# A change to a kernel

A Trainium2 kernel in raw Bass. Each change is traced through the code before it is run; then its result is given, and at the end why.

## The inputs

From the reference program:

~~~python
kernel_name = 'mk_conv_seq_d2_conv_nchw256_e588f0'
~~~

The reference program's inputs, by name, type and shape:

~~~text
x: float32 [8, 256, 128, 128]
L0_conv_pw1_w: float32 [256, 256]
L0_conv_pw1_b: float32 [256]
L0_conv_fc1_w: float32 [512, 256]
L0_conv_fc1_b: float32 [512]
L0_conv_fc2_w: float32 [256, 512]
L0_conv_fc2_b: float32 [256]
L0_conv_off_w: float32 [6, 256]
L0_conv_off_b: float32 [6]
L0_conv_dw3: float32 [256, 1, 3, 3]
L0_conv_dw5: float32 [256, 1, 5, 5]
L0_conv_dw7: float32 [256, 1, 7, 7]
L0_conv_pw_w: float32 [256, 768]
L0_conv_pw_b: float32 [256]
L1_conv_w_in: float32 [16, 256]
L1_conv_w_out: float32 [256, 16]
~~~

## The kernel

This version passes the check below. Parts that the changes do not touch are left out, as marked.

~~~python
from contextlib import ExitStack
import numpy as np
import concourse.bass as bass
from concourse import mybir
F32 = mybir.dt.float32
F16 = mybir.dt.float16
ALU = mybir.AluOpType
ACT = mybir.ActivationFunctionType
AX = mybir.AxisListType
P = 128
B, C = 8, 256
KH = C // P
PIX = P * P
ROWS = 4
CHUNK = ROWS * P
NCH = P // ROWS
XSLOTS = 4
PAD = 3
YP = P + 2 * PAD
TAP_ROWS = [(0, 3), (-1, 3), (1, 3), (-2, 2), (2, 2), (-3, 1), (3, 1)]
TSLOTS = sum(k for _, k in TAP_ROWS)
TCOLS = TSLOTS * P
PERIOD = 8
VCH = 4
BL = 32
HALF = NCH // 2
CR = 4
NV = P // VCH
HID = 2 * C
M = 16
NBINS = 180
OUT3 = 3 * P
OHU = 16
NOH = P // OHU
PW_SCALE = 64.0
PW1_SCALE = 8.0
SATURATED = 16.63553
XQ = 3 * NCH
FD, FA = 37, 3
OFFSETS, SHIFTS = 24, 31
LP, LA, LD = 30, 22, 73
def build(nc, t):
    with ExitStack() as ctx:
        def sb(name, shape, dt=F32):
            return ctx.enter_context(nc.sbuf_tensor(name, shape, dt))
        def sem(name):
            return ctx.enter_context(nc.semaphore(name))
# ... lines 48 to 51 left out
        for name in names:
            src = t[name]
            k[name] = sb("k_" + name, list(src.shape), F16 if name == "band" else F32)
        bias_hl = sb("bias_hl", [BL + 1, CHUNK], F16)
        w1h = sb("w1h", [P, KH, C], F16)
        w1l = sb("w1l", [P, KH, C], F16)
        ones16 = sb("ones16", [P, P], F16)
        ones = sb("ones", [P, P])
        wo16 = sb("wo16", [3 * M, C], F16)
        wol = sb("wol", [3 * M, C], F16)
        zeros16 = sb("zeros16", [1, NBINS], F16)
        arena = sb("arena", [P, 2 * P * YP], F16)
        hT = [arena[:, i * P * YP:(i + 1) * P * YP].rearrange("p (c y) -> p c y", y=YP) for i in range(2)]
        work2 = sb("work2", [P, 2 * 2 * TCOLS + 4 * OUT3 * 2], F16)
        gst0 = 4 * TCOLS
        gst = [work2[:, gst0 + 2 * OUT3 * s:gst0 + 2 * OUT3 * (s + 1)].bitcast(F32) for s in range(4)]
        MP = M * P
        f1 = work2[:, 0:4 * MP].bitcast(F32).rearrange("p (m c) -> p m c", m=M)
        mag_a = work2[:, 0:2 * MP].bitcast(F32)
        mag_b = work2[:, 2 * MP:4 * MP].bitcast(F32)
        gn = work2[:, 0:8 * P].bitcast(F32).rearrange("p (i u) -> p i u", i=4)
        bins = work2[0:1, 4 * MP:4 * MP + 14 * (NBINS + 2)].bitcast(F32).rearrange("p (i b) -> p i b", i=7)
        b1row = work2[0:BL + 1, 0:2 * CHUNK].bitcast(F32)
        b1h = work2[0:BL + 1, 2 * CHUNK:3 * CHUNK]
        woT = work2[0:3 * M, 3 * CHUNK:3 * CHUNK + 2 * C].bitcast(F32)
        G = ROWS * OUT3
        work3 = sb("work3", [P, 8 * G], F16)
# ... lines 79 to 85 left out
        EARLY = P - 16
        assert t3 >= 2 * G and CR == 4
        FC = 2 * KH * HID
# ... lines 89 to 93 left out
        def temp(*shape):
            size = int(np.prod(shape))
            a = work5[:, at[0]:at[0] + 2 * size].bitcast(F32)
            at[0] += 2 * size
            return a.rearrange("p (a b) -> p a b", a=shape[0]) if len(shape) == 2 else a
# ... lines 99 to 111 left out
        yst = [sb(f"yst{s}", [P, KH, CHUNK]) for s in range(2)]
# ... lines 113 to 131 left out
        R = sb("R", [P, TSLOTS])
# ... lines 133 to 144 left out
        ps = [ctx.enter_context(nc.psum_tensor(f"ps{i}", [P, 512], F32)) for i in range(8)]
        g_dram = nc.dram_tensor("conv_out", [P, P, OUT3], F32, kind="Internal").ap()
        y_dram = nc.dram_tensor("block_out", [KH, P, PIX], F32, kind="Internal").ap()
        e_dram = nc.dram_tensor("enhanced", [2 * M, P, P], F16, kind="Internal").ap()
# ... lines 149 to 159 left out
        t_ready = sem("t_ready")
        conv_ready, conv_out = sem("conv_ready"), sem("conv_out")
        g_out = [sem(f"g_out{s}") for s in range(4)]
        g_in = [sem(f"g_in{s}") for s in range(2)]
        g_early = sem("g_early")
        gh_done, glo_done = sem("gh_done"), sem("glo_done")
        xb_done, pw_ready = sem("xb_done"), sem("pw_ready")
        y_out = [sem(f"y_out{s}") for s in range(2)]
        xp_ready, xp_out = sem("xp_ready"), sem("xp_out")
        oh_in = [sem(f"oh_in{i}") for i in range(2)]
        ms_done, hist_done = sem("ms_done"), sem("hist_done")
        fcw_in = sem("fcw_in")
        sum_step = sem("sum_step")
        l_pe, l_act, l_dve = sem("l_pe"), sem("l_act"), sem("l_dve")
        e_out, e_in = sem("e_out"), [sem(f"e_in{i}") for i in range(2)]
        mix_ready, mix_out = sem("mix_ready"), sem("mix_out")
        passed = {e: sem("passed_" + e) for e in ("sp", "pool", "act", "dve", "pe")}
        SETUP = 17
        CX, C2, CV, CS = XSLOTS, 2, 2 * VCH, 6
        XI = 16 * XQ // XSLOTS
        XI1 = 16 * NCH // XSLOTS
        YI = 16 * NCH
        J4 = NCH // 4
        VS = 3 * NV
        SS = 1 + 2 * NCH
        block = ctx.enter_context(nc.Block())
        @block.sync
        def _(sp):
            for name in names:
                sp.dma_start(k[name][:], t[name]).then_inc(consts_in, 16)
            sp.dma_start(b1row, t["b1row"]).then_inc(consts_in, 16)
            sp.dma_start(woT, t["woT"]).then_inc(consts_in, 16)
            def load_x(n, phase, j, s):
                sp.wait_ge(x_used, n * XQ + j * 4 + (phase * NCH + 1 + s))
                src = x_in_d[bass.ds(n, 1), :, :, bass.ds((j * 4 + s) * CHUNK, CHUNK)].rearrange("n h p x -> p (n h) x")
                sp.dma_start(xr[s][:], src).then_inc(x_in[s], 16)
            def phase_a(n, onehots):
                sp.wait_ge(pw_ready, n * NCH + C2)
                sp.sem_inc(passed["sp"], 1)
                sp.dma_start(fc1T, t["fc1T"]).then_inc(fcw_in, 16)
                sp.dma_start(fc2T, t["fc2T"]).then_inc(fcw_in, 16)
                with sp.Fori(0, J4 // 4) as jj:
                    for i in range(8):
                        load_x(n, 0, jj * 2 + i // 4, i % 4)
                        if onehots and i % 2 == 0:
                            load_onehot(n, jj, i // 2)
                with sp.Fori(J4 // 4, J4 // 2) as jj:
                    for i in range(8):
                        load_x(n, 0, jj * 2 + i // 4, i % 4)
                sp.wait_ge(hb_ready, n * NCH + (NCH + CX))
                sp.wait_ge(x_used, n * XQ + (CX + NCH))
                sp.sem_inc(passed["sp"], 1)
            def load_onehot(n, jj, i):
                sp.wait_ge(hist_done, (n - 1) * NOH + jj * 4 + (i + 1))
                sp.sem_inc(passed["sp"], 1)
                sp.dma_start(onehot[i % 2], t["onehot"][:, bass.ds((jj * 4 + i) * OHU, OHU), :]).then_inc(oh_in[i % 2], 16)
            def load_enhanced(j, i):
                px = bass.ds((j * 4 + 2 * i) * CHUNK, 2 * CHUNK)
                sp.dma_start(enh_in[i][0:2 * M, :], e_flat[:, px]).then_inc(e_in[i], 16)
                sp.dma_start(enh_in[i][2 * M:3 * M, :], e_flat[0:M, px]).then_inc(e_in[i], 16)
            def load_y(n, j, s):
                sp.wait_ge(x_used, n * XQ + j * 4 + (NCH + 1 + s))
                sp.sem_inc(passed["sp"], 1)
                sp.dma_start(xr[s][:], y_dram[:, :, bass.ds((j * 4 + s) * CHUNK, CHUNK)].rearrange("h p x -> p h x"))\
                    .then_inc(x_in[s], 16)
            def store_out(n, j, s):
                sp.wait_ge(x_used, n * XQ + j * 4 + (NCH + CX + 1 + s))
                sp.sem_inc(passed["sp"], 1)
                sp.dma_start(out_d[bass.ds(n - 1, 1), :, :, bass.ds((j * 4 + s) * CHUNK, CHUNK)]
                             .rearrange("n h p x -> p (n h) x"), yst[s % 2][:]).then_inc(y_out[s % 2], 16)
            def start_mix(n):
                for i in range(2):
                    sp.wait_ge(y_out[i], (n - 1) * YI + (YI // 2 + 16))
                    sp.sem_inc(passed["sp"], 1)
                for s in range(4):
# ... lines 235 to 237 left out
                sp.sem_inc(passed["sp"], 1)
# ... lines 239 to 241 left out
                sp.sem_inc(passed["sp"], 1)
                for i in range(2):
                    load_enhanced(0, i)
            def mix_group(n, j, s, more):
                store_out(n, j, s)
                if more:
                    load_y(n, j + 1, s)
                    if s % 2:
                        sp.wait_ge(mix_ready, (n - 1) * NCH + j * 4 + (s + 1))
                        sp.sem_inc(passed["sp"], 1)
                        load_enhanced(j + 1, s // 2)
            def conv_group(n, j, g):
                for s in range(4):
                    sp.wait_ge(conv_out, n * P + j * 16 + (4 * g + s + 1 + CR))
                    sp.dma_start(g_dram[bass.ds(j * 16 + (4 * g + s), 1)].rearrange("c y f -> (c y) f"), gst[s])\
                        .then_inc(g_out[s], 16)
            def phase_c(n, mix):
                if mix:
                    start_mix(n)
                with sp.Fori(0, J4 - 1) as j:
                    for g in range(4):
                        conv_group(n, j, g)
                        if mix:
                            mix_group(n, j, g, True)
                for g in range(4):
                    conv_group(n, J4 - 1, g)
                    if mix:
                        mix_group(n, J4 - 1, g, False)
                    if g == 1:
                        for s in range(4):
                            sp.wait_ge(g_out[s], n * (16 * P // 4) + 16 * (EARLY // 4 + 1))
                            sp.sem_inc(passed["sp"], 1)
                        sp.dma_start(gl[0].rearrange("p (y f) -> p y f", y=ROWS)[0:EARLY], g_dram[0:EARLY, 0:ROWS, :])\
                            .then_inc(g_early, 16)
            def phase_d(n):
                for s in range(4):
                    sp.wait_ge(g_out[s], n * (16 * P // 4) + 16 * (P // 4 + 1))
                sp.wait_ge(x_used, n * XQ + (CX + 2 * NCH))
                sp.sem_inc(passed["sp"], 1)
                def load_d(j, s):
                    load_g(j, s)
                    load_x(n, 2, j, s)
                def load_g(j, s):
                    sp.wait_ge(glo_done, n * NCH + j * 4 + (s + 1))
                    sp.sem_inc(passed["sp"], 1)
                    sp.dma_start(gl[s % 2].rearrange("p (y f) -> p y f", y=ROWS),
                                 g_dram[:, bass.ds((j * 4 + s) * ROWS, ROWS), :]).then_inc(g_in[s % 2], 16)
                def store_y(j, s):
                    sp.wait_ge(x_used, n * XQ + j * 4 + (s + 1 + 2 * NCH + CX))
                    sp.sem_inc(passed["sp"], 1)
                    sp.dma_start(y_dram[:, :, bass.ds((j * 4 + s) * CHUNK, CHUNK)].rearrange("h p x -> p h x"),
                                 yst[s % 2][:]).then_inc(y_out[s % 2], 16)
                sp.dma_start(gl[0].rearrange("p (y f) -> p y f", y=ROWS)[EARLY:P], g_dram[EARLY:P, 0:ROWS, :])\
                    .then_inc(g_in[0], 16)
                load_g(0, 1)
                load_x(n, 2, 0, 0)
                load_x(n, 2, 0, 1)
                with sp.Fori(0, J4 - 1) as j:
                    for s in range(4):
                        load_d(j + (s + 2) // 4, (s + 2) % 4)
                        store_y(j, s)
                for s in range(4):
                    if s < 2:
                        load_d(J4 - 1, s + 2)
                    store_y(J4 - 1, s)
            e_flat = e_dram.rearrange("m y x -> m (y x)")
            phase_a(0, False)
            for s in range(XSLOTS):
                sp.sem_inc(x_in[s], XI1)
            phase_c(0, False)
            phase_d(0)
            with sp.Fori(1, B) as n:
                phase_a(n, True)
                phase_c(n, True)
                phase_d(n)
            with sp.Fori(0, NOH // 4) as jj:
                for i in range(4):
# ... lines 319 to 325 left out
            for g in range(4):
                mix_group(B, J4 - 1, g, False)
            for s in range(2):
                sp.wait_ge(y_out[s], 16 + B * YI)
        @block.gpsimd
        def _(pool):
            PL = nc.gpsimd
            pool.sem_inc(glo_done, C2)
            pool.sem_inc(v_step, CS)
            for h in range(2):
                PL.memset(hT[h][:, :, 0:PAD], 0.0).then_inc(setup, 1)
                PL.memset(hT[h][:, :, PAD + P:YP], 0.0).then_inc(setup, 1)
            def phase_a(n):
                pool.wait_ge(fc_pe, n * 5 + 1)
                pool.sem_inc(passed["pool"], 1)
                PL.memset(relu_lo[:, :], 0.0).then_inc(sum_step, 1)
                with pool.Fori(0, NCH) as c:
                    for h in range(2):
                        if h == 0:
                            pool.wait_ge(hi_done, n * NCH + (c + 1))
                        else:
                            pool.wait_ge(lo_done, n * NCH + (c + 1 + C2))
                        pool.sem_inc(passed["pool"], 1)
                        pool.wait_ge(sum_step, n * SS + c * 2 + (1 + h))
                        PL.tensor_tensor(relu_lo[:, :].rearrange("p (y c) -> p y c", y=ROWS),
                                         relu_lo[:, :].rearrange("p (y c) -> p y c", y=ROWS),
                                         hT[h][:, :, bass.ds(c * ROWS + PAD, ROWS)].rearrange("p c y -> p y c"), ALU.add)\
                            .then_inc(sum_step, 1)
            def load_taps(n, c, i):
                pool.wait_ge(v_step, n * VS + c * 6 + (3 * i + 1))
                pool.sem_inc(passed["pool"], 1)
                pool.dma_start(vbase[i][:], t["taps"][:, bass.ds((c * 2 + i) * VCH, VCH), :, :]).then_inc(v_in[i], 16)
            def split_taps(n, c, i, more=True):
                step = n * VS + c * 6 + 3 * i
                if more:
                    load_taps(n, c + i, 1 - i)
                pool.wait_ge(v_in[i], n * (16 * NV // 2) + c * 16 + 16)
                pool.wait_ge(v_step, step + CS)
                pool.sem_inc(passed["pool"], 1)
                PL.tensor_tensor(vsum[:], vbase[i][:], shifts[:].unsqueeze(1).to_broadcast([P, VCH, TSLOTS, PERIOD]),
                                 ALU.add).then_inc(v_step, 1)
                pool.wait_ge(t_ready, n * P + c * (2 * VCH) + (i * VCH + CV - VCH))
                pool.wait_ge(v_step, step + CS + 1)
                pool.sem_inc(passed["pool"], 1)
                PL.tensor_copy(vhl[i][0][:], vsum[:]).then_inc(v_step, 1)
                pool.wait_ge(v_step, step + CS + 2)
                PL.tensor_tensor(vhl[i][1][:], vsum[:], vhl[i][0][:], ALU.subtract).then_inc(v_step, 1)
            def add_block(n, j, s):
                pool.wait_ge(mix_out, (n - 1) * NCH + j * 4 + (s + 1 + C2))
                pool.wait_ge(x_in[s], n * XI + j * 16 + (XI1 + 16))
                PL.tensor_tensor(yst[s % 2][:], yst[s % 2][:], xr[s][:], ALU.add).then_inc(x_used, 1)
            def phase_c(n, mix):
                load_taps(n, 0, 0)
                pool.wait_ge(fc_dve, n * FD + SHIFTS)
                pool.sem_inc(passed["pool"], 1)
                split_taps(n, 0, 0)
                split_taps(n, 0, 1)
                with pool.Fori(0, J4 - 1) as j:
                    for i in range(2):
                        split_taps(n, j * 2 + (i + 1), 0)
                        split_taps(n, j * 2 + (i + 1), 1)
                        if mix:
                            add_block(n, j, 2 * i)
                            add_block(n, j, 2 * i + 1)
                split_taps(n, NV // 2 - 1, 0)
                split_taps(n, NV // 2 - 1, 1, more=False)
                if mix:
                    for s in range(4):
                        add_block(n, J4 - 1, s)
            def phase_d(n):
                with pool.Fori(0, J4) as j:
                    for s in range(4):
                        pool.wait_ge(gh_done, n * NCH + j * 4 + (s + 1))
                        PL.tensor_tensor(glo[s % 2], gl[s % 2], gh[s % 2], ALU.subtract).then_inc(glo_done, 1)
            phase_a(0)
            phase_c(0, False)
            phase_d(0)
            with pool.Fori(1, B) as n:
                phase_a(n)
                phase_c(n, True)
                phase_d(n)
            with pool.Fori(0, J4) as j:
                for s in range(4):
                    add_block(B, j, s)
        @block.scalar
        def _(act):
            S = nc.scalar
            for s in range(4):
                act.sem_inc(g_out[s], 16)
            for s in range(2):
                act.sem_inc(y_out[s], 16)
# ... lines 417 to 422 left out
            def flat(ap):
                return ap.rearrange("p m c -> p (m c)")
            def high_input(n, j, s):
                act.wait_ge(x_in[s], n * XI + j * 16 + 16)
                for h in range(KH):
                    ins = S.activation(xh[s % 2][:, h, :], xr[s][:, h, :], ACT.Identity,
                                       accum_out=xs[:, h, bass.ds(j * 4 + s, 1)])
                ins.then_inc(xh_done, 1)
            def relu_chunk(n, j, s):
                g = s % 2
# ... lines 433 to 440 left out
            def phase_a(n):
                with act.Fori(0, J4 - 1) as j:
                    for s in range(4):
                        relu_chunk(n, j, s)
                        high_input(n, j + (s + 2) // 4, (s + 2) % 4)
                for s in range(4):
                    relu_chunk(n, J4 - 1, s)
                    if s < 2:
                        high_input(n, J4 - 1, s + 2)
            def phase_b(n):
                act.wait_ge(fc_dve, n * FD + OFFSETS)
                S.activation(offt[:, :], off[:, :], ACT.Tanh).then_inc(fc_act, 1)
                act.wait_ge(fc_act, n * FA + 1)
                S.activation(th[:, 0:3], offt[:, 0:3], ACT.Tanh, scale=0.5).then_inc(fc_act, 1)
                S.activation(th[:, 3:6], offt[:, 3:6], ACT.Tanh).then_inc(fc_act, 1)
            def mix_group(n, j, g):
                act.wait_ge(mix_ready, (n - 1) * NCH + j * 4 + (g + 1))
                act.wait_ge(y_out[g % 2], (n - 1) * YI + j * 32 + (YI // 2 + 16 * (g // 2 + 1)))
                for h in range(KH):
                    ins = S.copy(yst[g % 2][:, h, :], ps[4 + 2 * (g % 2) + h][:, :])
                ins.then_inc(mix_out, 1)
            def phase_c(n, mix):
                with act.Fori(0, J4) as j:
                    for g in range(4):
                        for s in range(4):
                            act.wait_ge(conv_ready, n * P + j * 16 + (4 * g + s + 1 + CR))
                            act.wait_ge(g_out[s], n * (16 * P // 4) + j * 64 + 16 * (g + 1))
                            S.copy(gst[s], ps[s][:, 0:OUT3]).then_inc(conv_out, 1)
                        if mix:
                            mix_group(n, j, g)
            def phase_d(n):
                act.wait_ge(g_early, n * 16 + 16)
                act.sem_inc(passed["act"], 1)
                with act.Fori(0, J4) as j:
                    for s in range(4):
                        g = s % 2
                        act.wait_ge(g_in[g], n * (16 * NCH // 2) + j * 32 + 16 * (s // 2 + 1))
                        act.wait_ge(pw_ready, n * NCH + j * 4 + (s + 1))
                        S.copy(gh[g], gl[g]).then_inc(gh_done, 1)
                        act.wait_ge(x_in[s], n * XI + j * 16 + (2 * XI1 + 16))
                        for h in range(KH):
                            S.activation(xr[s][:, h, :], xr[s][:, h, :], ACT.Identity,
                                         bias=k["pwb"][:, h:h + 1]).then_inc(xb_done, 1)
            def phase_e1(n):
                for g in range(0, 8, 2):
                    act.wait_ge(l_pe, n * LP + (g + 1))
                    S.copy(flat(f1[:, 2 * g:2 * g + 2, :]), ps[g % 4][:, :]).then_inc(l_act, 1)
                for g in range(4):
                    act.wait_ge(l_pe, n * LP + (9 + 2 * g))
                    S.copy(flat(f2[:, 0, 4 * g:4 * g + 4, :]), ps[4 + g % 2][:, :]).then_inc(l_act, 1)
            def magnitudes(n):
                act.wait_ge(l_act, n * LA + 8)
                act.wait_ge(l_pe, n * LP + 16)
                S.activation(mag_a, flat(f2[:, 0, :, :]), ACT.Square).then_inc(l_act, 1)
                act.wait_ge(l_dve, n * LD + 10)
                S.activation(mag_b, mag_a, ACT.Sqrt).then_inc(l_act, 1)
            def columns_back(n, g):
                act.wait_ge(l_pe, n * LP + (19 + g))
                S.copy(flat(f1[:, 2 * g:2 * g + 2, :]), ps[g % 4][:, :]).then_inc(l_act, 1)
            def rows_back(n):
                for g in range(4):
                    act.wait_ge(l_pe, n * LP + (27 + g))
                    S.copy(flat(enh_hl[:, 0, 4 * g:4 * g + 4, :]), ps[4 + g % 3][:, :]).then_inc(l_act, 1)
            high_input(0, 0, 0)
            high_input(0, 0, 1)
            phase_a(0)
            phase_b(0)
            phase_c(0, False)
            phase_d(0)
            phase_e1(0)
            with act.Fori(1, B) as n:
                high_input(n, 0, 0)
                high_input(n, 0, 1)
                magnitudes(n - 1)
                phase_a(n)
                for g in range(5):
                    columns_back(n - 1, g)
                phase_b(n)
                for g in range(5, 8):
                    columns_back(n - 1, g)
                rows_back(n - 1)
                phase_c(n, True)
                phase_d(n)
                phase_e1(n)
            magnitudes(B - 1)
            for g in range(8):
                columns_back(B - 1, g)
# ... lines 528 to 532 left out
        def _(dve):
            V = nc.vector
# ... lines 535 to 543 left out
            dve.wait_ge(setup, SETUP - 7)
            V.tensor_scalar(b1h, b1row, PW1_SCALE, None, ALU.mult).then_inc(setup, 1)
            V.tensor_scalar(w1h[:, :, :], k["w1T"][:], PW1_SCALE, None, ALU.mult).then_inc(setup, 1)
            dve.wait_ge(setup, SETUP - 5)
            V.tensor_copy(bias_hl[0:1, :], b1h[0:1, :]).then_inc(setup, 1)
# ... lines 549 to 555 left out
            def flat(ap):
                return ap.rearrange("p m c -> p (m c)")
            def histogram_piece(n, jj, i):
                piece = magm[:, bass.ds((jj * 4 + i) * OHU, OHU)]
                dve.wait_ge(hist_done, n * NOH + jj * 4 + (i + 1))
                V.tensor_copy(ms[i % 2][:, :, 0], piece).then_inc(ms_done, 1)
                dve.wait_ge(ms_done, n * (2 * NOH) + jj * 8 + (2 * i + 1))
                V.tensor_tensor(ms[i % 2][:, :, 1], piece, ms[i % 2][:, :, 0], ALU.subtract).then_inc(ms_done, 1)
            def low_input(n, j, s):
                dve.wait_ge(xh_done, n * NCH + j * 4 + (s + 1))
                V.tensor_tensor(xl[s % 2], xr[s][:], xh[s % 2], ALU.subtract).then_inc(x_used, 1)
# ... lines 567 to 576 left out
            def phase_a(n, enhance):
                if not enhance:
                    with dve.Fori(0, J4 // 2 - 1) as jj:
                        for i in range(8):
                            chunk(n, jj, i)
                    for i in range(8):
                        chunk(n, J4 // 2 - 1, i, more=i < 6)
                    return
                with dve.Fori(0, NOH // 4) as jj:
                    for i in range(8):
                        if i % 2 == 0:
                            histogram_piece(n - 1, jj, i // 2)
                        chunk(n, jj, i)
                for c in range(NCH // 2, NCH):
                    chunk(n, c // 8, c % 8, more=c < NCH - 2)
                    if c == HALF:
                        histogram_out(n - 1)
                    if c == HALF + 2:
                        smooth(n - 1)
                    if c == HALF + 3:
                        find_peaks(n - 1)
                    if c == HALF + 4:
                        candidates(n - 1)
                    if c == HALF + 5:
                        take_largest(n - 1, 0)
                    if c == HALF + 6:
                        take_largest(n - 1, 1)
                    if c == HALF + 7:
                        single_peak(n - 1)
                    if c == HALF + 10:
                        near_peak(n - 1, 0)
                    if c == HALF + 11:
                        near_peak(n - 1, 1)
                    if c == HALF + 12:
                        gain_map(n - 1)
                    if c >= HALF + 12:
                        apply_gain(n - 1, c - HALF - 12)
            def phase_b(n):
                steps = [0]
                def step(ins):
                    steps[0] += 1
                    ins.then_inc(fc_dve, 1)
                def fc(ins):
                    step(ins)
                    dve.wait_ge(fc_dve, n * FD + steps[0])
                def fc_products(i):
                    dve.wait_ge(fc_pe, n * 5 + (i + 1))
# ... lines 624 to 633 left out
                assert steps[0] == 8, steps
                dve.wait_ge(ha_out, n * NCH + (NCH + C2))
                fc(V.tensor_reduce(g2[:, 1:2], relu_hi[:, :], AX.X, ALU.add))
                fc_products(3)
# ... lines 638 to 675 left out
            def phase_c(n):
                dve.sem_inc(passed["dve"], 1)
                with dve.Fori(0, NV // 2) as c:
                    for i in range(2):
                        dve.wait_ge(v_step, n * VS + c * 6 + (3 * i + CS + 3))
                        for ci in range(VCH):
                            u = ci % CR
                            dve.wait_ge(conv_ready, n * P + c * (2 * VCH) + (i * VCH + ci + 1))
                            for h in range(2):
                                ins = V.tensor_tensor(
                                    toep[u][h].rearrange("p (t a r) -> p t a r", t=TSLOTS, r=PERIOD),
                                    vhl[i][h][:, ci, :, :].unsqueeze(2).to_broadcast([P, TSLOTS, P // PERIOD, PERIOD]),
                                    k["band"][:].rearrange("p (a r) -> p a r", r=PERIOD).unsqueeze(1)
                                    .to_broadcast([P, TSLOTS, P // PERIOD, PERIOD]), ALU.mult)
                            ins.then_inc(t_ready, 1)
            def phase_d(n):
                def block_sum(j, s):
                    g = s % 2
                    dve.wait_ge(pw_ready, n * NCH + j * 4 + (s + 1 + C2))
                    dve.wait_ge(xb_done, n * (KH * NCH) + j * 8 + KH * (s + 1))
                    dve.wait_ge(y_out[g], n * YI + j * 32 + 16 * (s // 2 + 1))
                    dve.wait_ge(xp_ready, n * NCH + j * 4 + (s + 1))
                    for h in range(KH):
                        ins = V.scalar_tensor_tensor(out=yst[g][:, h, :], in0=ps[2 * g + h][:, :], scalar=1.0 / (PW1_SCALE * PW_SCALE),
                                                     in1=xr[s][:, h, :], op0=ALU.mult, op1=ALU.add)
                    ins.then_inc(x_used, 1)
                def project_out(j, s):
                    dve.wait_ge(xp_ready, n * NCH + j * 4 + (s + 1 + C2))
                    V.tensor_copy(xproj[:, :, bass.ds((j * 4 + s) * ROWS, ROWS)].rearrange("p m y -> p y m"),
                                  ps[4 + s % 2][:, 0:ROWS * M].rearrange("p (y m) -> p y m", y=ROWS)).then_inc(xp_out, 1)
                block_sum(0, 0)
                with dve.Fori(0, J4 - 1) as j:
                    for s in range(4):
                        block_sum(j + (s + 1) // 4, (s + 1) % 4)
                        project_out(j, s)
                for s in range(4):
                    if s < 3:
                        block_sum(J4 - 1, s + 1)
                    project_out(J4 - 1, s)
            done = [0]
            def st(n, ins):
                done[0] += 1
                ins.then_inc(l_dve, 1)
            def link(n, ins):
                st(n, ins)
                dve.wait_ge(l_dve, n * LD + done[0])
            def phase_e1(n):
                done[0] = 0
                for g in range(1, 8, 2):
                    dve.wait_ge(l_pe, n * LP + (g + 1))
                    st(n, V.tensor_copy(flat(f1[:, 2 * g:2 * g + 2, :]), ps[g % 4][:, :]))
                for g in range(4):
                    dve.wait_ge(l_pe, n * LP + (10 + 2 * g))
                    st(n, V.tensor_copy(flat(f2[:, 1, 4 * g:4 * g + 4, :]), ps[6 + g % 2][:, :]))
            def magnitudes(n):
                done[0] = 8
                dve.wait_ge(l_dve, n * LD + 8)
                dve.wait_ge(l_pe, n * LP + 16)
                link(n, V.tensor_tensor(mag_b, flat(f2[:, 1, :, :]), flat(f2[:, 1, :, :]), ALU.mult))
                dve.wait_ge(l_act, n * LA + 9)
                link(n, V.tensor_tensor(mag_a, mag_a, mag_b, ALU.add))
                dve.wait_ge(l_act, n * LA + 10)
                link(n, V.tensor_reduce(mag[:, :], mag_b.rearrange("p (m u) -> p u m", m=M), AX.X, ALU.add))
                link(n, V.tensor_tensor(magm[:, :], mag[:, :], k["high16"][:], ALU.mult))
                dve.sem_inc(passed["dve"], 1)
            N = NBINS
# ... lines 742 to 745 left out
            BIG = 1.0e30
            def histogram_out(n):
                done[0] = 12
                dve.wait_ge(hist_done, n * NOH + (NOH + C2))
                link(n, V.tensor_copy(h2[:, :], ps[4][0:2, 0:NBINS]))
            def smooth(n):
                dve.wait_ge(l_pe, n * LP + 17)
                link(n, V.tensor_copy(hp[:, 1:NBINS + 1], ps[5][0:1, 0:NBINS]))
                link(n, V.tensor_scalar(a_, hp[:, 0:N], 0.25, None, ALU.mult))
                link(n, V.scalar_tensor_tensor(out=b_, in0=hp[:, 1:N + 1], scalar=0.5, in1=a_, op0=ALU.mult, op1=ALU.add))
                link(n, V.scalar_tensor_tensor(out=es, in0=hp[:, 2:N + 2], scalar=0.25, in1=b_, op0=ALU.mult, op1=ALU.add))
                link(n, V.tensor_copy(e[:, 0:1], e[:, N:N + 1]))
                link(n, V.tensor_copy(e[:, N + 1:N + 2], e[:, 1:2]))
            def find_peaks(n):
                link(n, V.tensor_reduce(pc[:, 0:1], es, AX.X, ALU.add))
                link(n, V.tensor_scalar(pc[:, 1:2], pc[:, 0:1], 1.0 / N, None, ALU.mult))
                link(n, V.tensor_scalar(p1, es, pc[:, 1:2], None, ALU.is_gt))
                link(n, V.tensor_tensor(a_, es, e[:, 0:N], ALU.is_gt))
                link(n, V.tensor_tensor(b_, es, e[:, 2:N + 2], ALU.is_gt))
                link(n, V.tensor_tensor(p1, p1, a_, ALU.mult))
                link(n, V.tensor_tensor(p1, p1, b_, ALU.mult))
            def candidates(n):
                link(n, V.tensor_reduce(pc[:, 2:3], p1, AX.X, ALU.add))
                link(n, V.tensor_scalar(pc[:, 3:4], pc[:, 2:3], 0.5, None, ALU.is_lt))
                link(n, V.tensor_scalar(p1, p1, pc[:, 3:4], None, ALU.max))
                link(n, V.tensor_scalar(a_, p1, 1.0, BIG, ALU.subtract, ALU.mult))
                link(n, V.tensor_tensor(b_, p1, es, ALU.mult))
                link(n, V.tensor_tensor(msk, b_, a_, ALU.add))
# ... lines 774 to 783 left out
            def single_peak(n):
                link(n, V.tensor_scalar(pc[:, 10:11], pc[:, 2:3], 1.5, None, ALU.is_gt))
                link(n, V.tensor_scalar(pc[:, 11:12], pc[:, 10:11], -1.0, 1.0, ALU.mult, ALU.add))
                link(n, V.tensor_tensor(pc[:, 12:13], pc[:, 8:9], pc[:, 11:12], ALU.mult))
                link(n, V.scalar_tensor_tensor(out=pc[:, 9:10], in0=pc[:, 9:10], scalar=pc[:, 10:11], in1=pc[:, 12:13],
                                               op0=ALU.mult, op1=ALU.add))
                assert done[0] == 51, done
# ... lines 791 to 800 left out
            def gain_map(n):
                link(n, V.tensor_tensor(gn[:, 2, :], gn[:, 0, :], gn[:, 1, :], ALU.max))
                link(n, V.tensor_tensor(gn[:, 3, :], gn[:, 2, :], k["gain_d"][:], ALU.mult))
                link(n, V.tensor_tensor(gain[:, :], gn[:, 3, :], k["gain_lo"][:], ALU.add))
            def apply_gain(n, q):
                maps = f2[:, :, q * (M // 4):(q + 1) * (M // 4), :]
                st(n, V.tensor_tensor(maps, maps, gain[:, :].unsqueeze(1).unsqueeze(1).to_broadcast([P, 2, M // 4, P]),
                                      ALU.mult))
            def rows_back(n):
                assert done[0] == 69, done
                for g in range(4):
                    dve.wait_ge(l_act, n * LA + (19 + g))
                    st(n, V.tensor_tensor(flat(enh_hl[:, 1, 4 * g:4 * g + 4, :]), ps[4 + g % 3][:, :],
                                          flat(enh_hl[:, 0, 4 * g:4 * g + 4, :]), ALU.subtract))
                assert done[0] == LD, done
# ... lines 816 to 853 left out
        def _(pe):
            T = nc.tensor
# ... lines 856 to 862 left out
            def histogram_piece(n, jj, i):
                pe.wait_ge(ms_done, n * (2 * NOH) + jj * 8 + 2 * (i + 1))
                pe.wait_ge(oh_in[i % 2], n * (16 * NOH // 2) + jj * 32 + 16 * (i // 2 + 1))
                for u in range(OHU):
                    mm = T.matmul(ps[4][0:2, 0:NBINS], ms[i % 2][:, u, :], onehot[i % 2][:, u, :], start=False, stop=False,
                                  skip_group_check=True)
                mm.then_inc(hist_done, 1)
            def start_histogram():
                pe.sem_inc(passed["pe"], 1)
                T.matmul(ps[4][0:2, 0:NBINS], ones16[0:1, 0:2], zeros16[:, :], start=True, stop=False, skip_group_check=True)
            def chunk(n, jj, i):
# ... lines 874 to 882 left out
                for h in range(KH):
                    mm = T.matmul(ps[g][:, :], w1h[:, h, P:C], xl[g][:, h, :], start=False, stop=(h == KH - 1),
                                  skip_group_check=True)
                mm.then_inc(ha_ready, 1)
                pe.wait_ge(lo_done, n * NCH + jj * 8 + (i + 1))
                T.matmul(ps[2 + g][:, :], ones16[0:BL + 1, :], bias_hl[:, :], start=True, stop=False, skip_group_check=True)
                for r in range(ROWS):
                    for h in range(KH):
                        for part, w in ((xh, w1h), (xh, w1l), (xl, w1h)):
                            mm = T.matmul(ps[2 + g][:, r * P:(r + 1) * P], part[g][:, h, r * P:(r + 1) * P], w[:, h, 0:P],
                                          start=False, stop=(r == ROWS - 1 and h == KH - 1 and part is xl),
                                          skip_group_check=True)
                mm.then_inc(hb_ready, 1)
            def phase_a(n, enhance):
                if enhance:
                    for c in range(NCH):
                        chunk(n, c // 8, c % 8)
                        if c == 1:
                            pe.wait_ge(ms_done, (n - 1) * (2 * NOH) + 2)
                            start_histogram()
                        if c < HALF and c % 2:
                            histogram_piece(n - 1, c // 8, c % 8 // 2)
                        if c == HALF + 1:
                            histogram_sum(n - 1)
                        if c == HALF + 9:
                            spread_peaks(n - 1)
                else:
                    with pe.Fori(0, J4 // 2) as jj:
                        for i in range(8):
                            chunk(n, jj, i)
                pe.wait_ge(ha_out, n * NCH + (NCH + C2))
                pe.wait_ge(lo_done, n * NCH + (NCH + C2))
                pe.sem_inc(passed["pe"], 1)
            def relu_sums(n):
                pe.wait_ge(sum_step, n * SS + SS)
                pe.wait_ge(fc_dve, n * FD + 3)
                pe.sem_inc(passed["pe"], 1)
                for y in range(ROWS):
                    mm = T.matmul(ps[7][:, 6:7], relu_lo[:, y * P:(y + 1) * P], ones[:, 0:1], start=(y == 0), stop=(y == ROWS - 1))
                mm.then_inc(fc_pe, 1)
            def offset_products(n):
                pe.wait_ge(fc_dve, n * FD + 14)
                for h in range(KH):
                    mm = T.matmul(ps[7][:, 8:14], g2b[:, h, :], k["offT"][:, h, :], start=(h == 0), stop=(h == KH - 1))
                mm.then_inc(fc_pe, 1)
            def mean_products(n):
                pe.wait_ge(fc_dve, n * FD + 1)
                for o in range(KH):
                    for h in range(KH):
                        mm = T.matmul(ps[7][:, o:o + 1], k["w1T"][:, h, o * P:(o + 1) * P], xsum[:, h:h + 1],
                                      start=(h == 0), stop=(h == KH - 1))
                mm.then_inc(fc_pe, 1)
            def fc1_products(n):
                pe.wait_ge(fcw_in, n * 32 + 32)
                pe.wait_ge(fc_dve, n * FD + 2)
                for o in range(HID // P):
                    for h in range(KH):
                        mm = T.matmul(ps[7][:, KH + o:KH + o + 1], fc1T[:, h, o * P:(o + 1) * P], gap[:, h:h + 1],
                                      start=(h == 0), stop=(h == KH - 1))
                mm.then_inc(fc_pe, 1)
            def fc2_products(n):
                pe.wait_ge(fc_dve, n * FD + 10)
                for i in range(HID // P):
                    mm = T.matmul(ps[7][:, 2 * P:2 * P + C], hidb[:, i, :], fc2T[:, i, :], start=(i == 0), stop=(i == HID // P - 1))
                mm.then_inc(fc_pe, 1)
            def mix_group(n, j, g):
                i = g // 2
                pe.wait_ge(e_in[i], (n - 1) * (32 * J4) + j * 32 + 32)
                pe.wait_ge(mix_out, (n - 1) * NCH + j * 4 + (g + 1))
                for h in range(KH):
                    mm = T.matmul(ps[4 + 2 * (g % 2) + h][:, :], wol[:, h * P:(h + 1) * P],
                                  enh_in[i][:, (g % 2) * CHUNK:(g % 2 + 1) * CHUNK], start=True, stop=True)
                mm.then_inc(mix_ready, 1)
            def phase_c(n, mix):
                with pe.Fori(0, J4) as j:
                    for c in range(16):
                        u = c % CR
                        pe.wait_ge(t_ready, n * P + j * 16 + (c + 1 + CV))
                        pe.wait_ge(conv_out, n * P + j * 16 + (c + 1))
                        col = 0
                        for i, (dy, q) in enumerate(TAP_ROWS):
                            for hd, hw in ((0, 0), (0, 1), (1, 0)):
                                mm = T.matmul(ps[u][:, 0:q * P],
                                              hT[hd][:, bass.ds(j * 16 + c, 1), PAD + dy:PAD + dy + P].rearrange("p c y -> p (c y)"),
                                              toep[u][hw][:, col:col + q * P],
                                              start=(i == 0 and hd + hw == 0), stop=(i == len(TAP_ROWS) - 1 and hd == 1),
                                              skip_group_check=True)
                            col += q * P
                        mm.then_inc(conv_ready, 1)
                        if mix and c % 4 == 3:
                            mix_group(n, j, c // 4)
            def phase_d(n):
                def pointwise(j, s):
                    g = s % 2
                    pe.wait_ge(gh_done, n * NCH + j * 4 + (s + 1))
                    pe.wait_ge(x_used, n * XQ + j * 4 + (s + CX + 2 * NCH - 1))
                    parts = [a.rearrange("p (y q x) -> p q y x", y=ROWS, q=3) for a in (gh[g], glo[g])]
                    for i, (w, d) in enumerate(((pwh, 0), (pwl, 0), (pwh, 1))):
                        if d == 1:
                            pe.wait_ge(glo_done, n * NCH + j * 4 + (s + 1 + C2))
                            pe.sem_inc(passed["pe"], 1)
                        for h in range(KH):
                            for q in range(3):
                                mm = T.matmul(ps[2 * g + h][:, :], w[:, q, h * P:(h + 1) * P], parts[d][:, q, :, :],
                                              start=(i == 0 and q == 0), stop=(i == 2 and q == 2), skip_group_check=True)
                    mm.then_inc(pw_ready, 1)
                def project(j, s):
                    g = s % 2
                    pe.wait_ge(x_used, n * XQ + j * 4 + (s + 1 + CX + 2 * NCH))
                    pe.wait_ge(xp_out, n * NCH + j * 4 + (s + 1))
                    for r in range(ROWS):
                        for h in range(KH):
                            mm = T.matmul(ps[4 + g][:, r * M:(r + 1) * M], yst[g][:, h, r * P:(r + 1) * P], k["winT"][:, h, :],
                                          start=(h == 0), stop=(h == KH - 1))
                    mm.then_inc(xp_ready, 1)
                pe.wait_ge(fc_dve, n * FD + FD)
                pointwise(0, 0)
                with pe.Fori(0, J4 - 1) as j:
                    for s in range(4):
                        pointwise(j + (s + 1) // 4, (s + 1) % 4)
                        project(j, s)
                for s in range(4):
                    if s < 3:
                        pointwise(J4 - 1, s + 1)
                    project(J4 - 1, s)
            def phase_e1(n):
                pe.wait_ge(xp_out, n * NCH + (NCH + C2))
                for g in range(8):
                    if g >= 4:
                        pe.wait_ge(l_dve if g % 2 else l_act, n * (LD if g % 2 else LA) + ((g - 4) // 2 + 1))
                    for i in range(2):
                        mm = T.matmul(ps[g % 4][:, i * 2 * P:(i + 1) * 2 * P], xproj[:, 2 * g + i, :], k["dft_fwd"][:],
                                      start=True, stop=True)
                    mm.then_inc(l_pe, 1)
                pe.wait_ge(l_act, n * LA + 4)
                pe.wait_ge(l_dve, n * LD + 4)
                for g in range(4):
                    re, im = (f1[:, 4 * g:4 * g + 4, r * P:(r + 1) * P] for r in range(2))
                    if g >= 2:
                        pe.wait_ge(l_act, n * LA + (5 + g - 2))
                    T.matmul(ps[4 + g % 2][:, :], k["dft_c"][:], re, start=True, stop=False)
                    T.matmul(ps[4 + g % 2][:, :], k["dft_s"][:], im, start=False, stop=True).then_inc(l_pe, 1)
                    if g >= 2:
                        pe.wait_ge(l_dve, n * LD + (5 + g - 2))
                    T.matmul(ps[6 + g % 2][:, :], k["dft_c"][:], im, start=True, stop=False)
                    T.matmul(ps[6 + g % 2][:, :], k["dft_ns"][:], re, start=False, stop=True).then_inc(l_pe, 1)
            def histogram_sum(n):
                pe.wait_ge(l_dve, n * LD + 13)
                pe.sem_inc(passed["pe"], 1)
                T.matmul(ps[5][0:1, 0:NBINS], ones[0:2, 0:1], h2[:, :], start=True, stop=True).then_inc(l_pe, 1)
            def spread_peaks(n):
                pe.wait_ge(l_dve, n * LD + 51)
                pe.sem_inc(passed["pe"], 1)
                T.matmul(ps[6][:, 0:2], ones[0:1, :], pc[:, 8:10], start=True, stop=True).then_inc(l_pe, 1)
            def columns_back(n, g):
                pe.wait_ge(l_dve, n * LD + (66 + g // 2))
                pe.sem_inc(passed["pe"], 1)
                if g >= 4:
                    pe.wait_ge(l_act, n * LA + (11 + g - 4))
                for i in range(2):
                    m = 2 * g + i
                    T.matmul(ps[g % 4][:, i * 2 * P:(i + 1) * 2 * P], f2[:, 0, m, :], k["inv_cs"][:], start=True, stop=False)
                    mm = T.matmul(ps[g % 4][:, i * 2 * P:(i + 1) * 2 * P], f2[:, 1, m, :], k["inv_nsc"][:], start=False, stop=True)
                mm.then_inc(l_pe, 1)
            def rows_back(n):
                pe.wait_ge(l_act, n * LA + 18)
                for g in range(4):
                    if g == 3:
                        pe.wait_ge(l_dve, n * LD + 70)
                    for i in range(4):
                        m = 4 * g + i
                        T.matmul(ps[4 + g % 3][:, i * P:(i + 1) * P], f1[:, m, 0:P], k["inv_c"][:], start=True, stop=False)
                        mm = T.matmul(ps[4 + g % 3][:, i * P:(i + 1) * P], f1[:, m, P:2 * P], k["inv_ns"][:], start=False, stop=True)
                    mm.then_inc(l_pe, 1)
            phase_a(0, False)
            mean_products(0)
# ... lines 1059 to 1127 left out
def halves(a):
    return np.ascontiguousarray(np.swapaxes(a.reshape((-1, P) + a.shape[1:]), 0, 1))
# ... lines 1130 to 1140 left out
def kernel(**inputs):
# ... lines 1142 to 1147 left out
    arrays = {
        "x": a["x"].reshape(B, KH, P, PIX),
        "w1T": halves(a[L0 + "pw1_w"].T), "b1col": halves(a[L0 + "pw1_b"]),
        "b1row": np.tile(a[L0 + "pw1_b"][:P], (BL + 1, ROWS)),
        "fc1T": halves(a[L0 + "fc1_w"].T), "fc1b": halves(a[L0 + "fc1_b"]),
        "fc2T": halves(a[L0 + "fc2_w"].T), "fc2bB": np.tile(a[L0 + "fc2_b"][None], (P, 1)),
        "offT": halves(a[L0 + "off_w"][order].T), "offbB": np.tile(a[L0 + "off_b"][order][None], (P, 1)),
        "pwT": np.transpose(pw, (2, 1, 0)), "pwb": halves(a[L0 + "pw_b"]),
        "winT": halves(a["L1_conv_w_in"].T), "woT": np.tile(a["L1_conv_w_out"].T, (3, 1)),
# ... lines 1157 to 1161 left out
    t = {name: nc.dram_tensor("in_" + name, v.shape, mybir.dt.from_np(v.dtype), kind="ExternalInput").ap()
         for name, v in arrays.items()}
    t["out"] = nc.dram_tensor("out", (B, KH, P, PIX), F32, kind="ExternalOutput").ap()
# ... lines 1165 to 1168 left out
~~~

## The check

Each version is built for the chip and then run in the instruction-level simulator with its race detector on. The run must end, and the outputs must be finite and agree with the reference within bounds. A version can fail by a data race, a semaphore race, a deadlock, NaN or inf, wrong values, a read of memory that it has not written, or a refusal by the build. The simulator fills memory that was never written with NaN and refuses most reads of bytes that still belong to an earlier tile.

## Change 1, to the kernel above

~~~diff
--- before.py
+++ after.py
@@ -24,6 +24,7 @@
 VCH = 4
 BL = 32
 HALF = NCH // 2
+LATE = 3
 CR = 4
 NV = P // VCH
 HID = 2 * C
@@ -62,6 +63,8 @@
         zeros16 = sb("zeros16", [1, NBINS], F16)
         arena = sb("arena", [P, 2 * P * YP], F16)
         hT = [arena[:, i * P * YP:(i + 1) * P * YP].rearrange("p (c y) -> p c y", y=YP) for i in range(2)]
+        late = [arena[:, i * 2 * KH * CHUNK:(i + 1) * 2 * KH * CHUNK].bitcast(F32).rearrange("p (h x) -> p h x", h=KH)
+                for i in range(4 * LATE)]
         work2 = sb("work2", [P, 2 * 2 * TCOLS + 4 * OUT3 * 2], F16)
         gst0 = 4 * TCOLS
         gst = [work2[:, gst0 + 2 * OUT3 * s:gst0 + 2 * OUT3 * (s + 1)].bitcast(F32) for s in range(4)]
@@ -169,6 +172,7 @@
         oh_in = [sem(f"oh_in{i}") for i in range(2)]
         ms_done, hist_done = sem("ms_done"), sem("hist_done")
         fcw_in = sem("fcw_in")
+        pads = sem("pads")
         sum_step = sem("sum_step")
         l_pe, l_act, l_dve = sem("l_pe"), sem("l_act"), sem("l_dve")
         e_out, e_in = sem("e_out"), [sem(f"e_in{i}") for i in range(2)]
@@ -182,6 +186,8 @@
         J4 = NCH // 4
         VS = 3 * NV
         SS = 1 + 2 * NCH
+        def staged(j, s):
+            return late[4 * (j - (J4 - LATE)) + s] if isinstance(j, int) and j >= J4 - LATE else yst[s % 2]
         block = ctx.enter_context(nc.Block())
         @block.sync
         def _(sp):
@@ -290,20 +296,20 @@
                     sp.wait_ge(x_used, n * XQ + j * 4 + (s + 1 + 2 * NCH + CX))
                     sp.sem_inc(passed["sp"], 1)
                     sp.dma_start(y_dram[:, :, bass.ds((j * 4 + s) * CHUNK, CHUNK)].rearrange("h p x -> p h x"),
-                                 yst[s % 2][:]).then_inc(y_out[s % 2], 16)
+                                 staged(j, s)[:]).then_inc(y_out[s % 2], 16)
                 sp.dma_start(gl[0].rearrange("p (y f) -> p y f", y=ROWS)[EARLY:P], g_dram[EARLY:P, 0:ROWS, :])\
                     .then_inc(g_in[0], 16)
                 load_g(0, 1)
                 load_x(n, 2, 0, 0)
                 load_x(n, 2, 0, 1)
-                with sp.Fori(0, J4 - 1) as j:
+                with sp.Fori(0, J4 - LATE) as j:
                     for s in range(4):
                         load_d(j + (s + 2) // 4, (s + 2) % 4)
                         store_y(j, s)
-                for s in range(4):
-                    if s < 2:
-                        load_d(J4 - 1, s + 2)
-                    store_y(J4 - 1, s)
+                for c in range(NCH - 4 * LATE + 2, NCH):
+                    load_d(c // 4, c % 4)
+                for c in range(NCH - 4 * LATE, NCH):
+                    store_y(c // 4, c % 4)
             e_flat = e_dram.rearrange("m y x -> m (y x)")
             phase_a(0, False)
             for s in range(XSLOTS):
@@ -335,6 +341,14 @@
             for h in range(2):
                 PL.memset(hT[h][:, :, 0:PAD], 0.0).then_inc(setup, 1)
                 PL.memset(hT[h][:, :, PAD + P:YP], 0.0).then_inc(setup, 1)
+            def clear_pads(n):
+                for i in range(2):
+                    pool.wait_ge(y_out[i], (n - 1) * YI + (YI // 2 + 16))
+                pool.wait_ge(xp_ready, (n - 1) * NCH + (NCH + C2))
+                pool.sem_inc(passed["pool"], 1)
+                for h in range(2):
+                    PL.memset(hT[h][:, :, 0:PAD], 0.0).then_inc(pads, 1)
+                    PL.memset(hT[h][:, :, PAD + P:YP], 0.0).then_inc(pads, 1)
             def phase_a(n):
                 pool.wait_ge(fc_pe, n * 5 + 1)
                 pool.sem_inc(passed["pool"], 1)
@@ -401,6 +415,7 @@
             phase_c(0, False)
             phase_d(0)
             with pool.Fori(1, B) as n:
+                clear_pads(n)
                 phase_a(n)
                 phase_c(n, True)
                 phase_d(n)
@@ -512,6 +527,9 @@
                 high_input(n, 0, 0)
                 high_input(n, 0, 1)
                 magnitudes(n - 1)
+                for i in range(2):
+                    act.wait_ge(y_out[i], (n - 1) * YI + (YI // 2 + 16))
+                act.sem_inc(passed["act"], 1)
                 phase_a(n)
                 for g in range(5):
                     columns_back(n - 1, g)
@@ -693,10 +711,11 @@
                     g = s % 2
                     dve.wait_ge(pw_ready, n * NCH + j * 4 + (s + 1 + C2))
                     dve.wait_ge(xb_done, n * (KH * NCH) + j * 8 + KH * (s + 1))
-                    dve.wait_ge(y_out[g], n * YI + j * 32 + 16 * (s // 2 + 1))
+                    if staged(j, s) is yst[g]:
+                        dve.wait_ge(y_out[g], n * YI + j * 32 + 16 * (s // 2 + 1))
                     dve.wait_ge(xp_ready, n * NCH + j * 4 + (s + 1))
                     for h in range(KH):
-                        ins = V.scalar_tensor_tensor(out=yst[g][:, h, :], in0=ps[2 * g + h][:, :], scalar=1.0 / (PW1_SCALE * PW_SCALE),
+                        ins = V.scalar_tensor_tensor(out=staged(j, s)[:, h, :], in0=ps[2 * g + h][:, :], scalar=1.0 / (PW1_SCALE * PW_SCALE),
                                                      in1=xr[s][:, h, :], op0=ALU.mult, op1=ALU.add)
                     ins.then_inc(x_used, 1)
                 def project_out(j, s):
@@ -704,14 +723,14 @@
                     V.tensor_copy(xproj[:, :, bass.ds((j * 4 + s) * ROWS, ROWS)].rearrange("p m y -> p y m"),
                                   ps[4 + s % 2][:, 0:ROWS * M].rearrange("p (y m) -> p y m", y=ROWS)).then_inc(xp_out, 1)
                 block_sum(0, 0)
-                with dve.Fori(0, J4 - 1) as j:
+                with dve.Fori(0, J4 - LATE - 1) as j:
                     for s in range(4):
                         block_sum(j + (s + 1) // 4, (s + 1) % 4)
                         project_out(j, s)
-                for s in range(4):
-                    if s < 3:
-                        block_sum(J4 - 1, s + 1)
-                    project_out(J4 - 1, s)
+                for c in range(NCH - 4 * LATE - 4, NCH):
+                    if c < NCH - 1:
+                        block_sum((c + 1) // 4, (c + 1) % 4)
+                    project_out(c // 4, c % 4)
             done = [0]
             def st(n, ins):
                 done[0] += 1
@@ -992,19 +1011,19 @@
                     pe.wait_ge(xp_out, n * NCH + j * 4 + (s + 1))
                     for r in range(ROWS):
                         for h in range(KH):
-                            mm = T.matmul(ps[4 + g][:, r * M:(r + 1) * M], yst[g][:, h, r * P:(r + 1) * P], k["winT"][:, h, :],
+                            mm = T.matmul(ps[4 + g][:, r * M:(r + 1) * M], staged(j, s)[:, h, r * P:(r + 1) * P], k["winT"][:, h, :],
                                           start=(h == 0), stop=(h == KH - 1))
                     mm.then_inc(xp_ready, 1)
                 pe.wait_ge(fc_dve, n * FD + FD)
                 pointwise(0, 0)
-                with pe.Fori(0, J4 - 1) as j:
+                with pe.Fori(0, J4 - LATE - 1) as j:
                     for s in range(4):
                         pointwise(j + (s + 1) // 4, (s + 1) % 4)
                         project(j, s)
-                for s in range(4):
-                    if s < 3:
-                        pointwise(J4 - 1, s + 1)
-                    project(J4 - 1, s)
+                for c in range(NCH - 4 * LATE - 4, NCH):
+                    if c < NCH - 1:
+                        pointwise((c + 1) // 4, (c + 1) % 4)
+                    project(c // 4, c % 4)
             def phase_e1(n):
                 pe.wait_ge(xp_out, n * NCH + (NCH + C2))
                 for g in range(8):
~~~

### Trace

1. The diff, hunk by hunk.
- `LATE = 3`.
- `late`: 12 fp32 views `[P, 2, 512]` over `arena`, 2048 fp16 columns each.
- New semaphore `pads`.
- `staged(j, s)`: a `late` view for a Python int j >= 5, otherwise `yst[s % 2]`.
- SP `store_y`: its source is now `staged`. The loop runs 5 trips, then loads 22..31, then stores 20..31.
- Pool `clear_pads(n)`: waits on `y_out` and `xp_ready`, then four memsets. It is called before `phase_a(n)`.
- ACT: waits on both `y_out` before `phase_a(n)`.
- DVE `block_sum`: its output is `staged`, and the `y_out` wait remains only for `yst`. The loop is 4 trips plus a tail.
- PE `project`: reads `staged`, with the same 4-trip split.

2. Bounds. `arena` has 2*128*134 = 34304 fp16 columns and `late[11]` ends at 24576. The views therefore cover all of `hT[0]` (0..17152) and part of `hT[1]`. Each starts at a multiple of 4096 bytes, so the fp32 alignment rule holds. No SBUF is added. DVE writing SBUF, PE reading an fp32 stationary operand from SBUF and DMA reading SBUF are all legal. One extra semaphore is small next to the 256 on the core, of which some are reserved, though the full list is partly unseen.

3. Do all engines choose the same buffer for a chunk?
- DVE: `block_sum(0,0)` is `yst[0]`. The loop j=0..3 gives blocks 1..16, and the largest, 16, is j=4, still `yst`. The tail c=16..30 gives blocks 17..31 with int j. Blocks 17..19 use `yst`; block 20 is (5,0), `late[0]`; block 31 is `late[11]`.
- PE: projects 0..15 in the loop and 16..31 in the tail, with the same choice. Pointwise covers 0, 1..16, 17..31.
- SP: the loop j=0..4 stores 0..19 from `yst`, and the tail stores 20..31 from `late[0..11]`. Loads are 0, 1, then 2..21 in the loop, then 22..31.
No chunk is missed or doubled, and the choices agree.

4. Can SP hang by issuing loads 22..31 before store 20? For chunk c, `load_g` waits for `glo_done` n*32+c+1. With the initial 2, that means subtraction c-2. `load_x` waits for `x_used` n*96+64+c+1. With the CX offset of 4, that means block c-4. Load 31 thus needs block 27. Block 27 waits for pointwise 27, the bias, and `xp_ready` at 28, which is project 25; it no longer waits for a store. Project 25 needs block 25 and `xp_out`. The last blocks that wait for stores are 18 and 19, on stores 16 and 17. Both stores are issued in trip j=4 before loads 20 and 21. Nothing in the tail loads requires stores 20..31.

5. Is the dropped `y_out` wait needed for late blocks? Each `late` view is written once per image, so no earlier store of this image reads it. Stores of the previous image must be finished. `y_out[i]` starts at 16 and `phase_d(0)` adds 16 stores * 16 = 256, reaching 272. ACT waits at n=1 for 0 + 256 + 16 = 272. At n=2, image 1's phase_c and phase_d add 512, reaching 784, and the wait is 512+272 = 784. The target is the full total, so every store has landed.

6. Could several stores in flight on one `y_out` satisfy a partial wait? The DMA page of the Trainium skill warns that in-flight DMAs sharing a semaphore can fill a count early. Stores 18, 20, ..., 30 may all be in flight on `y_out[0]`. The next waits (ACT, Pool, `start_mix`, partly left out, then `mix_group` at j=0,g=0) ask for the complete 272 at n=1. Earlier, block 18 waits for store 16. Store 18 cannot be issued before block 18, so the count there is unambiguous. The first store of the following mixed phase needs Pool's `add_block`, which follows `clear_pads`, so it cannot help the Pool wait.

7. May DVE overwrite `hT` at block 20 while conv still reads it? Block 20 waits for `pw_ready` of pointwise 20, issued on PE after every conv matmul. The TensorE page states that matmuls complete in program order. Pool's phase_a reads of `hT` end with `sum_step`, on which PE waits in `relu_sums` before conv and pointwise. This is ordered.

8. May phase_a(n) overwrite `late` while project or a store still reads it? ACT's new wait covers the stores. `relu_chunk` consumes results PE produces after project 31, and PE order covers the projects. For DVE's writes of the low part into `hT[1]`, the wait lies in `chunk`, which is left out. The low part is formed from ACT's high part, and the `hi_done`/`lo_done` pair in Pool's code matches such an order. No printed line contradicts it, and no fault can be rested on the unseen line.

9. Are the pads zero when conv reads them? Late data overwrites pads in `hT[0]` and part of `hT[1]`. `clear_pads(n)` waits for both `y_out` totals and for `xp_ready` (n-1)*32+32+2, which is all 32 projects plus the initial 2. It then clears both pad strips of both halves. This also orders it after the DVE writes of `late`, since each project waited on `x_used`.

10. `pads` is incremented but nobody waits on it: is conv ordered after the memsets? Conv waits for `t_ready`. DVE raises that after `v_step`, which Pool raises in `split_taps`, after `clear_pads` in its queue. The GPSIMD page warns that cores may start the next instruction early. Yet an instruction completes only when all eight cores are done, and each core takes instructions in order. A completed later `v_step` instruction therefore implies the memsets are finished on every core. PE also waits on `sum_step` from later Pool instructions. The chain closes without `pads`.

11. Memsets against ACT writing `hT` in the same interval: pads are y 0..2 and 131..133, and the data is rows 3..130, as in Pool's read `c * ROWS + PAD`. The bytes are disjoint. The next late write in phase_d(n) follows DVE's own `v_step` waits, hence the memsets.

12. Could the new waits close a cycle? SP's phase_d(n-1) stores themselves wait only for `x_used`, which DVE raises before `phase_e1`; the loads ahead of them wait also for `glo_done`, which Pool raises in `phase_d`. ACT and Pool hold nothing those stores need. After the last image, `late` is not used again and the final `y_out` wait has unchanged totals, since the number of stores is the same.

13. Weighing: no printed line gives a fault. The riskiest access is the reuse of `hT` bytes across images. It is closed by ACT's wait on the full `y_out` total, and for the pads by `clear_pads` followed by the `v_step` to `t_ready` chain. The remaining doubt is DVE's left-out wait in `chunk`, plus unprinted users of `arena`. The forecast is a pass.

Verdict before the run: it passes the check (chance of passing: 86 in 100).

### Result

The version passed the check.

## Why change 1 passed

A near version failed with a data race:

~~~text
RaceCondition: Single-core race (core 0)
WRITE(arena) without proper synchronization with prior op READ(arena) which is PE instruction #4519, but this WRITE is only synchronized with PE instructions through #4518.
Prior Instruction I-8607 :  PE Matmult wait:S[xp_out]>=31 out=[dt.float32@ps4_set:[[512, 128], [1, 16]]] in=[dt.float32@k_winT_set:[[32, 128], [1, 16]], dt.float32@arena_set+10240:[[17152, 128], [1, 128]]] start_tensor_calc=True stop_tensor_calc=False tile_size=(128, 128) tile_position=(0, 0) 
Current Instruction I-2302 :  PL Memset out=[dt.float16@arena_set+17152:[[34304, 128], [134, 128], [1, 3]]] mode=Const constant=0  update:S[pads]++1
~~~

From that version to this one:

~~~diff
--- before.py
+++ after.py
@@ -345,4 +345,5 @@
                 for i in range(2):
                     pool.wait_ge(y_out[i], (n - 1) * YI + (YI // 2 + 16))
+                pool.wait_ge(xp_ready, (n - 1) * NCH + (NCH + C2))
                 pool.sem_inc(passed["pool"], 1)
                 for h in range(2):
~~~

The risky bytes are those `late` shares with the pad columns of `hT`. `clear_pads` zeroes them while PE may still read the last staged chunks. The `y_out` waits cannot order this. Stores 30 and 31 only follow `x_used` of their own blocks, so all stores can land while `project` of chunks 30 and 31 is still reading.

DVE's last `block_sum` waits for `xp_ready` 32. Two of those counts are initial, so only projects 0 to 29 are covered.

The near version lacked `pool.wait_ge(xp_ready, (n - 1) * NCH + (NCH + C2))`, and its message fits exactly. The prior op is a PE matmul with `wait:S[xp_out]>=31`, so project 30 of image 0. It reads `arena` at fp32 column 10240, which is fp16 column 20480 and the start of `late[10]`. The memset starts at 17152, the low pads of `hT[1]`, with step 134. Its strip 25 is at 20502 to 20504, inside the columns 20480 to 20735 being read. PE was covered only through #4518, the instruction just before.

With the line, Pool waits for 34, which is 32 projects plus the initial two. The count is attached to each project's last matmul, and the TensorE page of the Trainium skill says matmuls complete in program order. The deciding rule, that an overwrite by another engine must be synchronized with the completion of the earlier read, is shown by the message.

The trace in hindsight. The forecast was right.

Step 9 decided it: "which is all 32 projects plus the initial 2" recounts to 34 and is the wait the near version lacked. It did not say why `y_out` alone fails: a store of the last chunks proves its block was written, not that `project` has read it. Step 13 put ACT's `y_out` wait first, though the demonstrated race is closed by the `xp_ready` wait.

Steps 4, 5 and 6 recount: load 31 needs block 27, which needs project 25; the totals are 272 and 784.

Step 8 rested on left-out lines of `relu_chunk` and `chunk`, and said so for `chunk`. The pass settles in the simulator the doubts about DVE's overwrite there and about other users of `arena`. Chip behaviour was not run.

To carry over. When a staging buffer is moved into memory that another engine later clears, check that the clear's waits cover every reader: completed DMA stores of a chunk say nothing about matmuls reading the same chunk, unless a wait ahead of the stores covers them. Count which last readers each wait really covers, subtracting initial semaphore values.
